# Finer-grained hand-over of the last row pair's squares between the tensor, scalar and vector engines in the output layer norm

A Trainium2 kernel in raw Bass, reviewed for correctness before it was run.

## The reference

~~~python
import numpy as np
import jax
import jax.numpy as jnp
def _softmax(x, axis=-1):
    return jax.nn.softmax(x, axis=axis)
def _gelu(x):
    return jax.nn.gelu(x, approximate=True)
def _silu(x):
    return jax.nn.silu(x)
def _sigmoid(x):
    return jax.nn.sigmoid(x)
def _layernorm(x, axis=-1, eps=1e-05):
    m = jnp.mean(x, axis=axis, keepdims=True)
    v = jnp.var(x, axis=axis, keepdims=True)
    return (x - m) / jnp.sqrt(v + eps)
def _scatter_add(tgt, idx, src, axis=0):
    return tgt.at[idx].add(src)
def _segment_sum(src, seg, n):
    return jax.ops.segment_sum(src, seg, n)
kernel_name = 'mk_adj_preln_d1_adj_r2_b00a43'
def setup_inputs(seed: int=0):
    np.random.seed(seed)
    _w = jnp.asarray
    def _rec_inputs():
        import jax
        import jax.numpy as jnp
        _gk = jax.random.key(seed)
        x = 0.0001732 + 1 * jax.random.normal(jax.random.fold_in(_gk, 1), (5120, 64), jnp.float32)
        _a = jax.random.bernoulli(jax.random.fold_in(_gk, 2), 0.00078125, (5120, 5120))
        _af = _a.astype(jnp.float32)
        _af = _af * jax.random.uniform(jax.random.fold_in(_gk, 3), (5120, 5120), jnp.float32, 0.05, 0.02)
        adj = _af
        return (x, adj)
    x, adj = _rec_inputs()
    def _L0_gnn_setup():
        import jax, jax.numpy as jnp
        import numpy as np
        N_USERS = 2048
        N_ITEMS = 3072
        EMB = 64
        LN_EPS = 1e-05
        key = jax.random.key(seed)
        ks = jax.random.split(key, 10)
        N = N_USERS + N_ITEMS
        ego = jax.random.normal(ks[0], (N, EMB), jnp.float32)
        adj = (jax.random.uniform(ks[1], (N, N), jnp.float32) < 0.01).astype(jnp.float32) * 0.02
        xav = float(np.sqrt(6.0 / (EMB + EMB)))
        W_u = jax.random.uniform(ks[2], (EMB, EMB), jnp.float32, -xav, xav)
        W_i = jax.random.uniform(ks[3], (EMB, EMB), jnp.float32, -xav, xav)
        diag_u = jax.random.uniform(ks[4], (N_USERS,), jnp.float32, 0.99, 1.01)
        diag_i = jax.random.uniform(ks[5], (N_ITEMS,), jnp.float32, 0.99, 1.01)
        par_u = jax.random.uniform(ks[6], (2,), jnp.float32, 0.0, 0.99)
        par_i = jax.random.uniform(ks[7], (2,), jnp.float32, 0.0, 0.99)
        ln_gamma = jnp.ones((EMB,), jnp.float32)
        ln_beta = jnp.zeros((EMB,), jnp.float32)
        return {'ego_embeddings': ego, 'adj': adj, 'W_u': W_u, 'diag_u': diag_u, 'par_u': par_u, 'W_i': W_i, 'diag_i': diag_i, 'par_i': par_i, 'ln_gamma': ln_gamma, 'ln_beta': ln_beta}
    _L0_gnn_all = _L0_gnn_setup()
    _L0_gnn_in = {k: v for k, v in _L0_gnn_all.items() if k in ('W_u', 'diag_u', 'par_u', 'W_i', 'diag_i', 'par_i', 'ln_gamma', 'ln_beta')}
    del _L0_gnn_all
    return {'x': x, 'adj': adj, 'L0_gnn_W_u': _L0_gnn_in['W_u'], 'L0_gnn_diag_u': _L0_gnn_in['diag_u'], 'L0_gnn_par_u': _L0_gnn_in['par_u'], 'L0_gnn_W_i': _L0_gnn_in['W_i'], 'L0_gnn_diag_i': _L0_gnn_in['diag_i'], 'L0_gnn_par_i': _L0_gnn_in['par_i'], 'L0_gnn_ln_gamma': _L0_gnn_in['ln_gamma'], 'L0_gnn_ln_beta': _L0_gnn_in['ln_beta']}
def reference(x, adj, L0_gnn_W_u, L0_gnn_diag_u, L0_gnn_par_u, L0_gnn_W_i, L0_gnn_diag_i, L0_gnn_par_i, L0_gnn_ln_gamma, L0_gnn_ln_beta):
    import jax
    import jax.numpy as jnp
    def _L0_gnn_ref(ego_embeddings, adj, W_u, diag_u, par_u, W_i, diag_i, par_i, ln_gamma, ln_beta):
        import jax, jax.numpy as jnp
        import numpy as np
        N_USERS = 2048
        N_ITEMS = 3072
        EMB = 64
        LN_EPS = 1e-05
        nu = diag_u.shape[0]
        res = ego_embeddings
        ego_u = ego_embeddings[:nu]
        ego_i = ego_embeddings[nu:]
        u = par_u[0] * par_u[1] * (diag_u[:, None] * ego_u @ W_u) + ego_u
        i = par_i[0] * par_i[1] * (diag_i[:, None] * ego_i @ W_i) + ego_i
        e = jnp.concatenate([u, i], axis=0)
        h = adj @ (adj.T @ e)
        mu = jnp.mean(h, axis=-1, keepdims=True)
        var = jnp.var(h, axis=-1, keepdims=True)
        out = (h - mu) * jax.lax.rsqrt(var + LN_EPS) * ln_gamma + ln_beta + res
        return out
    h = jnp.maximum(_layernorm(x, axis=-1), 0.0)
    x = x + _L0_gnn_ref(h, adj, L0_gnn_W_u, L0_gnn_diag_u, L0_gnn_par_u, L0_gnn_W_i, L0_gnn_diag_i, L0_gnn_par_i, L0_gnn_ln_gamma, L0_gnn_ln_beta)
    return x
_drawn_inputs = setup_inputs
def setup_inputs(seed=0):
    import zlib
    import numpy as np
    out = dict(_drawn_inputs(seed))
    spreads = {'L0_gnn_ln_gamma': (1.0, 0.2), 'L0_gnn_ln_beta': (0.0, 0.1)}
    factors = {'L0_gnn_diag_u': 8.0, 'L0_gnn_W_i': 2.767, 'L0_gnn_diag_i': 8.0}
    for name, (base, spread) in spreads.items():
        noise = np.random.default_rng([zlib.crc32(name.encode()), seed]).standard_normal(out[name].shape)
        drawn = base * np.exp(spread * noise) if base else spread * noise
        out[name] = jnp.asarray(drawn.astype(out[name].dtype))
    for name, factor in factors.items():
        out[name] = (out[name] * factor).astype(out[name].dtype)
    return out
~~~

## The kernel before

This version passed the check below.

~~~python
import concourse.bass as bass
from concourse import mybir
from contextlib import ExitStack
def gnn_layer_kernel(nc, x, adj, W_u, diag_u, par_u, W_i, diag_i, par_i, gamma, beta, out):
    fp32 = mybir.dt.float32
    ALU = mybir.AluOpType
    ACT = mybir.ActivationFunctionType
    AX = mybir.AxisListType
    P = 128
    Q = 32
    NQ = P // Q
    N, D = x.shape
    BANK = 512
    ROWS = BANK
    GROUPS = N // ROWS
    PAIRS = GROUPS // 2
    RB = ROWS // P
    WIDTH = 2 * BANK
    PANELS = N // WIDTH
    BLOCKS = WIDTH // P
    SEG = WIDTH // NQ
    BY_PE = (4, 3, 3)
    BY_DVE = (2, 2, 2)
    EARLY_UNITS = (3, 4, 4)
    UNIT = BLOCKS // 2
    UNITS = tuple(groups * BLOCKS // UNIT for groups in BY_DVE)
    RETAINED = tuple(pe + dve for pe, dve in zip(BY_PE, BY_DVE))
    HELD_TILES = BLOCKS // 2
    RING = 6
    PLACES = 2 * RING // UNIT
    EARLY = 4
    FIRST_LAG = 3
    USER_GROUPS = diag_u.shape[0] // ROWS
    USER_PAIRS = USER_GROUPS // 2
    USER_BLOCKS = USER_GROUPS * RB
    ALL_BLOCKS = GROUPS * RB
    UB = 2 * RB
    EPS = 1e-5
    ctx = ExitStack()
    with ctx:
        def sb(name, shape, dt=fp32):
            return ctx.enter_context(nc.sbuf_tensor(name, shape, dt))
        def pb(name, shape, dt=fp32):
            return ctx.enter_context(nc.psum_tensor(name, shape, dt))
        def sem(name):
            return ctx.enter_context(nc.semaphore(name))
        panel = sb("panel", [P, GROUPS, RB * WIDTH])
        x_sb = sb("x_sb", [P, ALL_BLOCKS, D])
        e_sb = sb("e_sb", [P, ALL_BLOCKS, D])
        at_ring = sb("at_ring", [P, RING, 2, ROWS])
        tT_sb = sb("tT_sb", [D, WIDTH])
        t_blocks = sb("t_blocks", [P, BLOCKS, D])
        t_strided = sb("t_strided", [P, BLOCKS, D])
        ident = sb("ident", [P, P])
        w_blk = sb("w_blk", [P, 2, P])
        c_blk = sb("c_blk", [P, P])
        cg_blk = sb("cg_blk", [P, P])
        diag_sb = sb("diag_sb", [P, ALL_BLOCKS])
        par_sb = sb("par_sb", [P, 2, 2])
        par_product = sb("par_product", [P, 2, 1])
        gamma_sb = sb("gamma_sb", [P, D])
        beta_sb = sb("beta_sb", [P, D])
        eps_sb = sb("eps_sb", [P, 1])
        ones_sb = sb("ones_sb", [P, 1])
        root_warm = sb("root_warm", [P, 1])
        stats = sb("stats", [P, 2 * PAIRS, 5, UB])
        h_ps = [pb(f"h_ps{k}", [P, BANK]) for k in range(PAIRS)]
        tT_ps = pb("tT_ps", [P, BANK])
        tr_ps = [pb(f"tr_ps{k}", [P, BANK]) for k in range(2)]
        x_in = [sem(f"x_in{u}") for u in range(PAIRS)]
        diag_in = sem("diag_in")
        affine_in = sem("affine_in")
        w_in = sem("w_in")
        w_zeroed = sem("w_zeroed")
        eps_ready = sem("eps_ready")
        ones_ready = sem("ones_ready")
        ident_ready = sem("ident_ready")
        c_ready = sem("c_ready")
        centred = sem("centred")
        squared = sem("squared")
        summed = sem("summed")
        rooted = sem("rooted")
        normed = sem("normed")
        root_warmed = sem("root_warmed")
        ego_ready = sem("ego_ready")
        ego_turned = sem("ego_turned")
        egoT_ready = sem("egoT_ready")
        y_ready = sem("y_ready")
        res_summed = sem("res_summed")
        res_ready = sem("res_ready")
        e_ready = sem("e_ready")
        h_zeroed = sem("h_zeroed")
        natural_in = [sem(f"natural_in{g}") for g in range(GROUPS)]
        second_in = [sem(f"second_in{g}") for g in range(GROUPS)]
        t_summed = sem("t_summed")
        tr_filled = sem("tr_filled")
        tr_emptied = sem("tr_emptied")
        tT_ready = sem("tT_ready")
        t_turned = sem("t_turned")
        t_ready = sem("t_ready")
        at_filled = sem("at_filled")
        at_used = sem("at_used")
        unit_turned = sem("unit_turned")
        unit_back = sem("unit_back")
        h_summed = sem("h_summed")
        hT_ready = sem("hT_ready")
        h_turned = sem("h_turned")
        out_ready = sem("out_ready")
        last_out_ready = sem("last_out_ready")
        out_normed = sem("out_normed")
        out_scaled = sem("out_scaled")
        stored = sem("stored")
        vstep = sem("vstep")
        pstep = sem("pstep")
        LAST = PANELS - 1
        def of_panel(values, p):
            return (values[0] if p == 0 else values[2]) if isinstance(p, int) else values[1]
        def by_pe(p):
            return of_panel(BY_PE, p)
        def units(p):
            return of_panel(UNITS, p)
        def retained(p):
            return by_pe(p) + of_panel(BY_DVE, p)
        def full_pairs(p):
            return retained(p) // 2
        def before(p, values):
            return 0 if isinstance(p, int) and p == 0 else p * values[1] + (values[0] - values[1])
        def tiles_before(p):
            return before(p, [groups * BLOCKS for groups in BY_PE])
        def units_before(p):
            return before(p, UNITS)
        def pairs_before(p):
            return before(p, [groups // 2 for groups in RETAINED])
        def entries_before(p):
            return before(p, [(PAIRS - groups // 2) * BLOCKS for groups in RETAINED])
        def seconds_before(p, g):
            return before(p, [16 * NQ * int(g >= groups) for groups in RETAINED])
        def slot_natural(g):
            return panel[:, g, :].rearrange("p (r c) -> p r c", r=RB)
        def slot_columns(g, b):
            return slot_natural(g)[:, :, b * P:(b + 1) * P]
        def slots_second(k, b, halves):
            pair = panel[:, 2 * k + halves.start:2 * k + halves.stop, :].rearrange("p g (m c b) -> p (g m) c b", c=Q, b=BLOCKS)
            return pair[:, :, :, b]
        def unit_of(p, j):
            return by_pe(p) + j * UNIT // BLOCKS, j * UNIT % BLOCKS
        def unit_tiles(j):
            j = j % PLACES
            return at_ring[:, :, :, :].rearrange("p e h i -> p (e h) i")[:, j * UNIT:(j + 1) * UNIT, :]
        def work(g, k):
            return panel[:, g, k * BANK:(k + 1) * BANK]
        def rows64(ap):
            return ap.rearrange("p (n d) -> p n d", d=D)
        def by_group(bank):
            return bank[:, :].rearrange("p (r h d) -> p h r d", h=2, d=D)
        def per_row(ap):
            return ap.rearrange("p (n o) -> p n o", o=1).to_broadcast([P, UB, D])
        def per_column(ap):
            return ap.rearrange("p (o d) -> p o d", o=1).to_broadcast([P, UB, D])
        def unit(t, u):
            return t[:, u * UB:(u + 1) * UB, :]
        def load_natural(eng, g, p):
            src = adj[g * ROWS:(g + 1) * ROWS, bass.ds(p * WIDTH, WIDTH)]
            eng.dma_start(slot_natural(g), src.rearrange("(p r) c -> p r c", p=P)).then_inc(natural_in[g], 16)
        def load_second(eng, g, p, quadrants):
            for q in quadrants:
                src = adj[g * ROWS:(g + 1) * ROWS, bass.ds(p * WIDTH + q * SEG, SEG)]
                dst = panel[q * Q:(q + 1) * Q, g, :].rearrange("p (m c) -> p m c", c=SEG)
                eng.dma_start(dst, src.rearrange("(m p) c -> p m c", p=Q)).then_inc(second_in[g], 16)
        EGO_SLOT = GROUPS - 1
        OUT_SLOT = 0
        block = ctx.enter_context(nc.Block())
        @block.sync
        def _(sp):
            def load_x(u):
                src = x[u * 2 * ROWS:(u + 1) * 2 * ROWS, :].rearrange("(g p r) d -> p g (r d)", p=P, r=RB)
                dst = unit(x_sb, u).rearrange("p (g r) d -> p g (r d)", r=RB)
                sp.dma_start(dst, src).then_inc(x_in[u], 16)
            load_x(0)
            load_natural(sp, 0, 0)
            sp.wait_ge(w_zeroed, 1)
            for s, W in enumerate((W_u, W_i)):
                for half in range(2):
                    sp.dma_start(w_blk[half * D:(half + 1) * D, s, half * D:(half + 1) * D], W[:, :]).then_inc(w_in, 16)
            for u in range(1, PAIRS):
                load_x(u)
            for g in range(1, GROUPS):
                if g == EGO_SLOT:
                    sp.wait_ge(e_ready, PAIRS)
                load_natural(sp, g, 0)
            def second_loads(p):
                for g in range(retained(p), GROUPS):
                    sp.wait_ge(t_summed, p * GROUPS + (g + 1))
                    load_second(sp, g, p, range(0, NQ // 2))
            def next_natural_loads(p):
                for g in range(GROUPS):
                    if g < 2 * full_pairs(p):
                        sp.wait_ge(h_summed, pairs_before(p) + (g // 2 + 1))
                    elif g < retained(p):
                        sp.wait_ge(at_used, entries_before(p) + BLOCKS)
                    else:
                        sp.wait_ge(at_filled, entries_before(p) + (g // 2 - full_pairs(p) + 1) * BLOCKS)
                    load_natural(sp, g, p + 1)
            second_loads(0)
            next_natural_loads(0)
            with sp.Fori(1, LAST) as p:
                second_loads(p)
                next_natural_loads(p)
            second_loads(LAST)
            for k in range(PAIRS):
                if k < PAIRS - 1:
                    sp.wait_ge(out_ready, k + 1)
                for half in range(2):
                    if k == PAIRS - 1:
                        sp.wait_ge(last_out_ready, half + 1)
                    g = 2 * k + half
                    dst = out[g * ROWS:(g + 1) * ROWS, :].rearrange("(p r) d -> p (r d)", p=P)
                    src = x_sb[:, g * RB:(g + 1) * RB, :].rearrange("p r d -> p (r d)")
                    sp.dma_start(dst, src).then_inc(stored, 16)
            sp.wait_ge(stored, 16 * 2 * PAIRS)
        @block.gpsimd
        def _(pool):
            pool.memset(w_blk[:, :, :], 0.0).then_inc(w_zeroed, 1)
            pool.memset(ident[:, :], 0.0).then_inc(pstep, 1)
            pool.memset(ones_sb[:, :], 1.0).then_inc(ones_ready, 1)
            pool.wait_ge(pstep, 1)
            pool.affine_select(out=ident[:, :], in_=ident[:, :], compare_op=ALU.not_equal, fill=1.0,
                               base=0, pattern=[[-1, P]], channel_multiplier=1).then_inc(ident_ready, 1)
            for u in range(PAIRS):
                pool.wait_ge(ego_ready, u + 1)
                pool.tensor_tensor(unit(x_sb, u), unit(x_sb, u), unit(e_sb, u), ALU.add).then_inc(res_summed, 1)
            def units_back(p):
                for j in range(units(p)):
                    g, b = unit_of(p, j)
                    if b == 0:
                        pool.wait_ge(t_summed, p * GROUPS + (g + 1))
                    pool.wait_ge(unit_turned, units_before(p) + (j + 1))
                    dst = slot_natural(g)[:, :, b * P:(b + UNIT) * P].rearrange("c s (b i) -> c b s i", i=P)
                    src = unit_tiles(j).rearrange("c b (s i) -> c b s i", i=P)
                    one = ones_sb[:, :].rearrange("p (b s i) -> p b s i", b=1, s=1).to_broadcast([P, UNIT, RB, P])
                    pool.tensor_tensor(dst, src, one, ALU.mult).then_inc(unit_back, 1)
            pool.wait_ge(ones_ready, 1)
            units_back(0)
            pool.wait_ge(affine_in, 16 * 2)
            for u in range(PAIRS):
                pool.wait_ge(res_summed, u + 1)
                pool.tensor_tensor(unit(x_sb, u), unit(x_sb, u), per_column(beta_sb[:, :]),
                                   ALU.add).then_inc(res_ready, 1)
            pool.memset(c_blk[:, :], 0.0).then_inc(pstep, 1)
            pool.wait_ge(pstep, 2)
            for half in range(2):
                pool.memset(c_blk[half * D:(half + 1) * D, half * D:(half + 1) * D], -1.0 / D).then_inc(pstep, 1)
            pool.wait_ge(pstep, 4)
            pool.wait_ge(ident_ready, 1)
            pool.tensor_tensor(c_blk[:, :], c_blk[:, :], ident[:, :], ALU.add).then_inc(pstep, 1)
            pool.wait_ge(pstep, 5)
            pool.tensor_tensor(cg_blk[:, :].rearrange("p (h d) -> p h d", h=2),
                               c_blk[:, :].rearrange("p (h d) -> p h d", h=2),
                               gamma_sb[:, :].rearrange("p (o d) -> p o d", o=1).to_broadcast([P, 2, D]),
                               ALU.mult).then_inc(c_ready, 1)
            with pool.Fori(1, LAST) as p:
                units_back(p)
            units_back(LAST)
            for k in range(PAIRS - 1):
                c = rows64(work(OUT_SLOT, k % 2))
                pool.wait_ge(out_normed, 2 * k + 2)
                pool.tensor_tensor(c, c, per_column(gamma_sb[:, :]), ALU.mult).then_inc(out_scaled, 1)
                pool.wait_ge(out_scaled, k + 1)
                pool.tensor_tensor(unit(x_sb, k), unit(x_sb, k), c, ALU.add).then_inc(out_ready, 1)
        @block.scalar
        def _(act):
            for n, par in enumerate((par_u, par_i)):
                act.dma_start(par_sb[:, n, :], par.rearrange("(o n) -> o n", o=1).to_broadcast([P, 2])).then_inc(diag_in, 16)
            for blocks, diag in ((slice(0, USER_BLOCKS), diag_u), (slice(USER_BLOCKS, ALL_BLOCKS), diag_i)):
                act.dma_start(diag_sb[:, blocks].rearrange("p (g r) -> p g r", r=RB),
                              diag.rearrange("(g p r) -> p g r", p=P, r=RB)).then_inc(diag_in, 16)
            act.wait_ge(eps_ready, 1)
            nc.scalar.activation(root_warm[:, :], eps_sb[:, :], ACT.Sqrt).then_inc(root_warmed, 1)
            def squares(n):
                act.wait_ge(centred, n + 1)
                slot = EGO_SLOT if n < PAIRS else OUT_SLOT
                nc.scalar.activation(work(slot, 2 + n % 2), work(slot, n % 2), ACT.Square).then_inc(squared, 1)
            def root(n):
                act.wait_ge(summed, n + 1)
                nc.scalar.activation(stats[:, n, 3, :], stats[:, n, 2, :], ACT.Sqrt,
                                     bias=eps_sb[:, 0:1], scale=1.0 / D).then_inc(rooted, 1)
            def egoT_copy(u):
                act.wait_ge(ego_turned, u + 1)
                if u >= 2:
                    act.wait_ge(y_ready, u - 1)
                nc.scalar.activation(work(EGO_SLOT, 4 + u % 2), h_ps[u][:, :], ACT.Copy).then_inc(egoT_ready, 1)
            squares(0)
            for u in range(PAIRS):
                if 1 <= u < PAIRS - 1:
                    squares(u + 1)
                root(u)
                act.wait_ge(normed, u + 1)
                nc.scalar.activation(unit(e_sb, u), rows64(work(EGO_SLOT, u % 2)), ACT.Relu).then_inc(ego_ready, 1)
                egoT_copy(u)
                if u == 0:
                    squares(1)
            for t, v in ((gamma_sb, gamma), (beta_sb, beta)):
                act.dma_start(t[:, :], v.rearrange("(o n) -> o n", o=1).to_broadcast([P, D])).then_inc(affine_in, 16)
            def slot_back(p, g, blocks=range(BLOCKS)):
                for b in blocks:
                    n = g * BLOCKS + b
                    act.wait_ge(tr_filled, tiles_before(p) + (n + 1))
                    src = tr_ps[n % 2][:, :].rearrange("c (r s p) -> c s p r", r=RB, s=RB)
                    dst = slot_columns(g, b).rearrange("c s (p r) -> c s p r", r=RB)
                    nc.scalar.activation(dst, src, ACT.Copy).then_inc(tr_emptied, 1)
            def load_second_half(p, g):
                act.wait_ge(t_summed, p * GROUPS + (g + 1))
                load_second(act, g, p, range(NQ // 2, NQ))
            def panel_of_act(p):
                held_back = by_pe(p) - 1
                for g in range(held_back):
                    slot_back(p, g)
                slot_back(p, held_back, range(HELD_TILES))
                for g in range(retained(p), GROUPS - 1):
                    load_second_half(p, g)
                act.wait_ge(t_summed, p * GROUPS + GROUPS)
                nc.scalar.activation(tT_sb[:, BANK:WIDTH], tT_ps[D:P, :], ACT.Copy).then_inc(tT_ready, 1)
                slot_back(p, held_back, range(HELD_TILES, BLOCKS))
                load_second_half(p, GROUPS - 1)
            panel_of_act(0)
            with act.Fori(1, LAST) as p:
                panel_of_act(p)
            panel_of_act(LAST)
            def squares_h(k):
                n = PAIRS + k
                act.wait_ge(h_turned, k + 1)
                for half in range(2):
                    for r in range(RB):
                        j = half * RB + r
                        last = nc.scalar.activation(work(OUT_SLOT, 2)[:, j * D:(j + 1) * D],
                                                    by_group(tr_ps[k % 2])[:, half, r, :], ACT.Square,
                                                    accum_out=stats[:, n, 2, j:j + 1])
                last.then_inc(squared, 1)
                act.wait_ge(squared, n + 1)
                nc.scalar.activation(stats[:, n, 3, :], stats[:, n, 2, :], ACT.Sqrt,
                                     bias=eps_sb[:, 0:1], scale=1.0 / D).then_inc(rooted, 1)
            def hT_copy(k):
                if k < full_pairs(LAST):
                    act.wait_ge(h_summed, pairs_before(LAST) + (k + 1))
                else:
                    act.wait_ge(at_used, entries_before(LAST) + (k - full_pairs(LAST) + 1) * BLOCKS)
                if k >= 2:
                    act.wait_ge(h_turned, k - 1)
                nc.scalar.activation(work(OUT_SLOT, 4 + k % 2), h_ps[k][:, :], ACT.Copy).then_inc(hT_ready, 1)
            hT_copy(0)
            for k in range(1, PAIRS):
                squares_h(k - 1)
                hT_copy(k)
            n = 2 * PAIRS - 1
            act.wait_ge(h_turned, PAIRS)
            for half in range(2):
                dst = work(OUT_SLOT, 3).rearrange("p (h r d) -> p h r d", h=2, d=D)[:, half, :, :]
                nc.scalar.activation(dst, by_group(tr_ps[(PAIRS - 1) % 2])[:, half, :, :],
                                     ACT.Square).then_inc(squared, 1)
            act.wait_ge(summed, PAIRS + 2)
            nc.scalar.activation(stats[:, n, 3, :], stats[:, n, 2, :], ACT.Sqrt,
                                 bias=eps_sb[:, 0:1], scale=1.0 / D).then_inc(rooted, 1)
        @block.vector
        def _(dve):
            chain = [0]
            def link(ins):
                chain[0] += 1
                ins.then_inc(vstep, 1)
                dve.wait_ge(vstep, chain[0])
            nc.vector.memset(eps_sb[:, :], EPS).then_inc(eps_ready, 1)
            def centre(n, src, dst):
                link(nc.vector.reduce_sum(stats[:, n, 0, :], src, axis=AX.X))
                link(nc.vector.tensor_scalar(stats[:, n, 1, :], stats[:, n, 0, :], -1.0 / D, None, ALU.mult))
                nc.vector.tensor_tensor(dst, src, per_row(stats[:, n, 1, :]), ALU.add).then_inc(centred, 1)
            def square_sum(n, slot):
                dve.wait_ge(squared, n + 1)
                nc.vector.reduce_sum(stats[:, n, 2, :], rows64(work(slot, 2 + n % 2)), axis=AX.X).then_inc(summed, 1)
            def norm(n, slot):
                dve.wait_ge(rooted, n + 1)
                link(nc.vector.reciprocal(stats[:, n, 4, :], stats[:, n, 3, :]))
                c = rows64(work(slot, n % 2))
                return nc.vector.tensor_tensor(c, c, per_row(stats[:, n, 4, :]), ALU.mult)
            def e_rows(u):
                dve.wait_ge(y_ready, u + 1)
                y = rows64(h_ps[u][:, :])
                scaled = rows64(work(EGO_SLOT, 6))
                if u:
                    dve.wait_ge(e_ready, u)
                link(nc.vector.tensor_tensor(scaled, y, per_row(diag_sb[:, u * UB:(u + 1) * UB]), ALU.mult))
                dve.wait_ge(res_summed, u + 1)
                nc.vector.tensor_tensor(unit(e_sb, u), unit(e_sb, u), scaled, ALU.add).then_inc(e_ready, 1)
                nc.vector.memset(h_ps[u][:, :], 0.0).then_inc(h_zeroed, 1)
            def centre_x(u):
                dve.wait_ge(x_in[u], 16)
                if u >= 2:
                    dve.wait_ge(ego_ready, u - 1)
                centre(u, unit(x_sb, u), rows64(work(EGO_SLOT, u % 2)))
            centre_x(0)
            square_sum(0, EGO_SLOT)
            norm(0, EGO_SLOT).then_inc(normed, 1)
            dve.wait_ge(diag_in, 16 * 4)
            link(nc.vector.tensor_tensor(par_product[:, :, :], par_sb[:, :, 0:1], par_sb[:, :, 1:2], ALU.mult))
            for n, blocks in enumerate((slice(0, USER_BLOCKS), slice(USER_BLOCKS, ALL_BLOCKS))):
                link(nc.vector.tensor_scalar(diag_sb[:, blocks], diag_sb[:, blocks], par_product[:, n, :],
                                             None, ALU.mult))
            def turn_units(p, some):
                for j in some:
                    g, b = unit_of(p, j)
                    if j == 0 and not (isinstance(p, int) and p == 0):
                        dve.wait_ge(at_used, entries_before(p))
                    if j >= PLACES:
                        dve.wait_ge(unit_back, units_before(p) + (j + 1 - PLACES))
                    if b == 0:
                        dve.wait_ge(natural_in[g], p * 16 + 16)
                    for rows in range(NQ):
                        for cols in range(NQ):
                            src = slot_natural(g)[rows * Q:(rows + 1) * Q, :, b * P:(b + UNIT) * P]
                            src = src.rearrange("p r (b q c) -> p b r q c", b=UNIT, q=NQ)[:, :, :, cols, :]
                            dst = unit_tiles(j)[cols * Q:(cols + 1) * Q, :, :]
                            dst = dst.rearrange("c b (q j r) -> c b r q j", q=NQ, r=RB)[:, :, :, rows, :]
                            turned = nc.vector.transpose(dst, src)
                    turned.then_inc(unit_turned, 1)
            centre_x(1)
            e_rows(0)
            for u in range(1, PAIRS):
                if u + 1 < PAIRS:
                    centre_x(u + 1)
                square_sum(u, EGO_SLOT)
                norm(u, EGO_SLOT).then_inc(normed, 1)
                if u >= 2:
                    e_rows(u - 1)
            def take_tT(p):
                dve.wait_ge(t_summed, p * GROUPS + GROUPS)
                nc.vector.tensor_copy(tT_sb[:, 0:BANK], tT_ps[0:D, :]).then_inc(tT_ready, 1)
                take_t(p, 0, t_blocks)
            def take_t(p, n, t):
                dve.wait_ge(t_turned, 2 * p + (n + 1))
                nc.vector.tensor_copy(t[:, :, :], rows64(tT_ps[:, :])).then_inc(t_ready, 1)
            def wait_second(p, g):
                dve.wait_ge(second_in[g], seconds_before(p, g) + 16 * NQ)
            def second_halves(p, k):
                return slice(max(retained(p) - 2 * k, 0), 2)
            def wait_pair(p, k):
                for half in range(second_halves(p, k).start, 2):
                    wait_second(p, 2 * k + half)
            def turn_second(p, k, b, halves):
                n = (k - full_pairs(p)) * BLOCKS + b
                if n >= RING:
                    dve.wait_ge(at_used, entries_before(p) + (n + 1 - RING))
                turned = nc.vector.transpose(at_ring[:, n % RING, halves, :].rearrange("p g (m c) -> p (g m) c", c=Q),
                                             slots_second(k, b, halves))
                if halves.stop == 2:
                    turned.then_inc(at_filled, 1)
            def panel_of_dve(p):
                early = of_panel(EARLY_UNITS, p)
                if isinstance(p, int) and p == 0:
                    turn_units(0, range(1))
                    e_rows(PAIRS - 1)
                    turn_units(0, range(1, early))
                else:
                    turn_units(p, range(early))
                take_tT(p)
                turn_units(p, range(early, units(p)))
                dve.wait_ge(unit_back, units_before(p) + units(p))
                for k in range(full_pairs(p), PAIRS):
                    wait_pair(p, k)
                    for b in range(BLOCKS):
                        if (k, b) == (full_pairs(p), EARLY):
                            take_t(p, 1, t_strided)
                        turn_second(p, k, b, second_halves(p, k))
            panel_of_dve(0)
            with dve.Fori(1, LAST) as p:
                panel_of_dve(p)
            def scaled_rows(n, bank, half, dst):
                rstd = stats[:, n, 4, half * RB:(half + 1) * RB].rearrange("p (r o) -> p r o", o=1)
                return nc.vector.tensor_tensor(dst.rearrange("p (h r) d -> p h r d", h=2)[:, half, :, :],
                                               by_group(bank)[:, half, :, :], rstd.to_broadcast([P, RB, D]), ALU.mult)
            def norm_h(k):
                n = PAIRS + k
                dve.wait_ge(rooted, n + 1)
                link(nc.vector.reciprocal(stats[:, n, 4, :], stats[:, n, 3, :]))
                if k >= 2:
                    dve.wait_ge(out_ready, k - 1)
                for half in range(2):
                    scaled_rows(n, tr_ps[k % 2], half, rows64(work(OUT_SLOT, k % 2))).then_inc(out_normed, 1)
            turn_units(LAST, range(EARLY_UNITS[2]))
            take_tT(LAST)
            turn_units(LAST, range(EARLY_UNITS[2], units(LAST)))
            dve.wait_ge(unit_back, units_before(LAST) + units(LAST))
            for k in range(full_pairs(LAST), PAIRS - 1):
                wait_pair(LAST, k)
                for b in range(BLOCKS):
                    if (k, b) == (PAIRS - 3, BLOCKS - 2):
                        norm_h(0)
                    if (k, b) == (full_pairs(LAST), EARLY):
                        take_t(LAST, 1, t_strided)
                    turn_second(LAST, k, b, second_halves(LAST, k))
            norm_h(1)
            for half in range(2):
                wait_second(LAST, GROUPS - 2 + half)
                for b in range(RING // 2):
                    turn_second(LAST, PAIRS - 1, b, slice(half, half + 1))
            for b in range(RING // 2, BLOCKS):
                if b == BLOCKS - 2:
                    norm_h(2)
                turn_second(LAST, PAIRS - 1, b, slice(0, 2))
            norm_h(3)
            n = 2 * PAIRS - 1
            for half in range(2):
                dve.wait_ge(squared, n + 1 + half)
                nc.vector.reduce_sum(stats[:, n, 2, half * RB:(half + 1) * RB],
                                     rows64(work(OUT_SLOT, 3))[:, half * RB:(half + 1) * RB, :],
                                     axis=AX.X).then_inc(summed, 1)
            dve.wait_ge(rooted, n + 1)
            link(nc.vector.reciprocal(stats[:, n, 4, :], stats[:, n, 3, :]))
            dve.wait_ge(h_turned, PAIRS + 1)
            dve.wait_ge(res_ready, PAIRS)
            for half in range(2):
                last = scaled_rows(n, tT_ps, half, rows64(work(OUT_SLOT, 6)))
            link(last)
            for half in range(2):
                g = GROUPS - 2 + half
                nc.vector.tensor_tensor(x_sb[:, g * RB:(g + 1) * RB, :], x_sb[:, g * RB:(g + 1) * RB, :],
                                        rows64(work(OUT_SLOT, 6))[:, half * RB:(half + 1) * RB, :],
                                        ALU.add).then_inc(last_out_ready, 1)
        @block.tensor
        def _(pe):
            def turn_ego(u):
                pe.wait_ge(ego_ready, u + 1)
                for j in range(RB):
                    last = nc.tensor.transpose(h_ps[u][:, j * P:(j + 1) * P],
                                               e_sb[:, u * UB + 2 * j:u * UB + 2 * j + 2, :], ident[:, :])
                last.then_inc(ego_turned, 1)
            def times_W(u):
                pe.wait_ge(egoT_ready, u + 1)
                for j in range(RB):
                    last = nc.tensor.matmul(h_ps[u][:, j * P:(j + 1) * P],
                                            work(EGO_SLOT, 4 + u % 2)[:, j * P:(j + 1) * P],
                                            w_blk[:, 0 if u < USER_PAIRS else 1, :], start=True, stop=True)
                last.then_inc(y_ready, 1)
            def turn_tiles(p, g, blocks):
                for b in blocks:
                    n = g * BLOCKS + b
                    if n >= 2:
                        pe.wait_ge(tr_emptied, tiles_before(p) + (n - 1))
                    for rb in range(RB):
                        last = nc.tensor.transpose(tr_ps[n % 2][:, rb * P:(rb + 1) * P],
                                                   slot_columns(g, b)[:, rb, :], ident[:, :])
                    last.then_inc(tr_filled, 1)
            def tiles_beside(p, g):
                if 1 <= g < by_pe(p):
                    return g - 1, range(BLOCKS)
                if g == by_pe(p):
                    return g - 1, range(HELD_TILES)
                return None, ()
            def sum_t(p, g, turned, blocks):
                pe.wait_ge(natural_in[g], p * 16 + 16)
                for rb in range(RB):
                    for half in range(2):
                        last = nc.tensor.matmul(tT_ps[half * D:(half + 1) * D, :], e_sb[:, g * RB + rb, :],
                                                slot_natural(g)[:, rb, half * BANK:(half + 1) * BANK],
                                                start=(g == 0 and rb == 0),
                                                stop=(g == GROUPS - 1 and rb == RB - 1))
                    if rb == RB - 1:
                        last.then_inc(t_summed, 1)
                    turn_tiles(p, turned, blocks[len(blocks) * rb // RB:len(blocks) * (rb + 1) // RB])
            def turn_t(columns):
                for b in range(BLOCKS):
                    last = nc.tensor.transpose(tT_ps[:, b * D:(b + 1) * D], columns(b), ident[0:D, 0:D])
                last.then_inc(t_turned, 1)
            def finish_t(p):
                held_back = by_pe(p) - 1
                turn_tiles(p, held_back, range(HELD_TILES, HELD_TILES + 1))
                pe.wait_ge(tT_ready, 2 * p + 2)
                turn_tiles(p, held_back, range(HELD_TILES + 1, HELD_TILES + 2))
                turn_t(lambda b: tT_sb[:, b * P:(b + 1) * P])
                turn_tiles(p, held_back, range(HELD_TILES + 2, BLOCKS))
            def rows_of_h(k):
                pe.wait_ge(hT_ready, k + 1)
                if k >= 2:
                    pe.wait_ge(out_normed, 2 * (k - 1))
                if k == 0:
                    pe.wait_ge(c_ready, 1)
                rows = work(OUT_SLOT, 4 + k % 2).rearrange("d (p r) -> d r p", r=RB)
                for matrix, bank in ((c_blk, tr_ps[k % 2]), (cg_blk, tT_ps))[:1 if k < PAIRS - 1 else 2]:
                    for rb in range(RB):
                        last = nc.tensor.matmul(bank[:, rb * P:(rb + 1) * P], rows[:, rb, :], matrix[:, :],
                                                start=True, stop=True)
                    last.then_inc(h_turned, 1)
            def sum_h(p, k, between=None):
                if k == 0:
                    pe.wait_ge(t_ready, 2 * p + 1)
                if k == full_pairs(p):
                    pe.wait_ge(t_ready, 2 * p + 2)
                if 2 * k < by_pe(p):
                    pe.wait_ge(tr_emptied, tiles_before(p) + min(2 * k + 2, by_pe(p)) * BLOCKS)
                if by_pe(p) < 2 * k + 2 and 2 * k < retained(p):
                    groups = min(2 * k + 2, retained(p)) - by_pe(p)
                    pe.wait_ge(unit_back, units_before(p) + groups * BLOCKS // UNIT)
                for b in range(BLOCKS):
                    if b == BLOCKS // 2 and between is not None:
                        rows_of_h(between)
                    n = (k - full_pairs(p)) * BLOCKS + b
                    if k >= full_pairs(p):
                        pe.wait_ge(at_filled, entries_before(p) + (n + 1))
                    for half in range(2):
                        if 2 * k + half < retained(p):
                            t, tile = t_blocks, slot_columns(2 * k + half, b)
                        else:
                            t, tile = t_strided, at_ring[:, n % RING, half, :]
                        last = nc.tensor.matmul(h_ps[k][half * D:(half + 1) * D, :], t[:, b, :], tile,
                                                start=False, stop=True, skip_group_check=True)
                    if k >= full_pairs(p):
                        last.then_inc(at_used, 1)
                if k < full_pairs(p):
                    last.then_inc(h_summed, 1)
                if k == 0:
                    turn_t(lambda b: tT_sb[:, :].rearrange("d (c b) -> d c b", b=BLOCKS)[:, :, b])
            pe.wait_ge(ident_ready, 1)
            turn_ego(0)
            pe.wait_ge(w_in, 16 * 4)
            times_W(0)
            for g in range(GROUPS):
                if 1 <= g < PAIRS:
                    turn_ego(g)
                if g == 1:
                    times_W(1)
                if g % 2 == 0:
                    pe.wait_ge(e_ready, g // 2 + 1)
                sum_t(0, g, *tiles_beside(0, g - FIRST_LAG))
                if 2 <= g < PAIRS:
                    times_W(g)
            finish_t(0)
            pe.wait_ge(h_zeroed, PAIRS)
            for k in range(PAIRS):
                sum_h(0, k)
            def panel_t(p):
                for g in range(GROUPS):
                    sum_t(p, g, *tiles_beside(p, g))
                finish_t(p)
            with pe.Fori(1, LAST) as p:
                panel_t(p)
                for k in range(PAIRS):
                    sum_h(p, k)
            panel_t(LAST)
            for k in range(PAIRS):
                sum_h(LAST, k, k - 1 if k else None)
            rows_of_h(PAIRS - 1)
_INS = ['x', 'adj', 'L0_gnn_W_u', 'L0_gnn_diag_u', 'L0_gnn_par_u', 'L0_gnn_W_i', 'L0_gnn_diag_i',
        'L0_gnn_par_i', 'L0_gnn_ln_gamma', 'L0_gnn_ln_beta']
_OUTS = [((5120, 64), 'float32')]
def kernel(**inputs):
    import numpy as _np
    import concourse.bacc as _bacc
    from concourse import mybir as _mybir
    from concourse.bass_utils import run_bass_kernel_spmd as _run
    nc = _bacc.Bacc("TRN2", target_bir_lowering=False, num_devices=1,
                    dynamic_dma_scratch_size=1024)
    arrays, args = {}, []
    for name in _INS:
        a = _np.ascontiguousarray(inputs[name])
        arrays[f"in_{name}_dram"] = a
        args.append(nc.dram_tensor(f"in_{name}_dram", a.shape, _mybir.dt.from_np(a.dtype), kind="ExternalInput").ap())
    for i, (shape, dtype) in enumerate(_OUTS):
        dt = _mybir.dt.from_np(_np.dtype(dtype))
        args.append(nc.dram_tensor(f"out_{i}_dram", shape, dt, kind="ExternalOutput").ap())
    gnn_layer_kernel(nc, *args)
    r = _run(nc, [arrays], core_ids=[0])
    return r.results[0]["out_0_dram"]
~~~

## The change

The tail of the kernel is a serial chain: centring matmuls for the last pair, squares on the scalar engine, sums on the vector engine, then root and scaling. This version splits that chain by row blocks instead of by group, so the scalar engine squares row blocks 0 and 1 as soon as their two matmuls finish, while the tensor engine computes blocks 2 and 3. An extra `h_turned` increment marks the midpoint, the vector engine's sums follow the same split, and its wait for the gamma-scaled copy rises by one to match.

~~~diff
--- before.py
+++ after.py
@@ -168,8 +168,11 @@
                 dst = panel[q * Q:(q + 1) * Q, g, :].rearrange("p (m c) -> p m c", c=SEG)
                 eng.dma_start(dst, src.rearrange("(m p) c -> p m c", p=Q)).then_inc(second_in[g], 16)
         EGO_SLOT = GROUPS - 1
         OUT_SLOT = 0
+        last_squares = work(OUT_SLOT, 3).rearrange("p (h r d) -> p h r d", h=2, d=D)
+        def last_part(ap, part):
+            return ap[:, :, part * (RB // 2):(part + 1) * (RB // 2)]
         block = ctx.enter_context(nc.Block())
         @block.sync
         def _(sp):
             def load_x(u):
@@ -351,12 +354,11 @@
             for k in range(1, PAIRS):
                 squares_h(k - 1)
                 hT_copy(k)
             n = 2 * PAIRS - 1
-            act.wait_ge(h_turned, PAIRS)
-            for half in range(2):
-                dst = work(OUT_SLOT, 3).rearrange("p (h r d) -> p h r d", h=2, d=D)[:, half, :, :]
-                nc.scalar.activation(dst, by_group(tr_ps[(PAIRS - 1) % 2])[:, half, :, :],
+            for part in range(2):
+                act.wait_ge(h_turned, PAIRS + part)
+                nc.scalar.activation(last_part(last_squares, part), last_part(by_group(tr_ps[(PAIRS - 1) % 2]), part),
                                      ACT.Square).then_inc(squared, 1)
             act.wait_ge(summed, PAIRS + 2)
             nc.scalar.activation(stats[:, n, 3, :], stats[:, n, 2, :], ACT.Sqrt,
                                  bias=eps_sb[:, 0:1], scale=1.0 / D).then_inc(rooted, 1)
@@ -505,16 +507,15 @@
                     norm_h(2)
                 turn_second(LAST, PAIRS - 1, b, slice(0, 2))
             norm_h(3)
             n = 2 * PAIRS - 1
-            for half in range(2):
-                dve.wait_ge(squared, n + 1 + half)
-                nc.vector.reduce_sum(stats[:, n, 2, half * RB:(half + 1) * RB],
-                                     rows64(work(OUT_SLOT, 3))[:, half * RB:(half + 1) * RB, :],
-                                     axis=AX.X).then_inc(summed, 1)
+            for part in range(2):
+                dve.wait_ge(squared, n + 1 + part)
+                nc.vector.reduce_sum(last_part(stats[:, n, 2, :].rearrange("p (h r) -> p h r", h=2), part),
+                                     last_part(last_squares, part), axis=AX.X).then_inc(summed, 1)
             dve.wait_ge(rooted, n + 1)
             link(nc.vector.reciprocal(stats[:, n, 4, :], stats[:, n, 3, :]))
-            dve.wait_ge(h_turned, PAIRS + 1)
+            dve.wait_ge(h_turned, PAIRS + 2)
             dve.wait_ge(res_ready, PAIRS)
             for half in range(2):
                 last = scaled_rows(n, tT_ps, half, rows64(work(OUT_SLOT, 6)))
             link(last)
@@ -585,8 +586,10 @@
                 for matrix, bank in ((c_blk, tr_ps[k % 2]), (cg_blk, tT_ps))[:1 if k < PAIRS - 1 else 2]:
                     for rb in range(RB):
                         last = nc.tensor.matmul(bank[:, rb * P:(rb + 1) * P], rows[:, rb, :], matrix[:, :],
                                                 start=True, stop=True)
+                        if k == PAIRS - 1 and matrix is c_blk and rb == RB // 2 - 1:
+                            last.then_inc(h_turned, 1)
                     last.then_inc(h_turned, 1)
             def sum_h(p, k, between=None):
                 if k == 0:
                     pe.wait_ge(t_ready, 2 * p + 1)
~~~

## The check

The check is the build for the chip, then a run in the instruction-level simulator with its race detector on. The run must end, and the outputs must be finite and agree with the reference within bounds. The ways it can end:

A. it passes
B. a data race: two accesses to the same memory (SBUF, PSUM or DRAM) that nothing orders, a PSUM bank conflict among them
C. a semaphore race: a wait that different increments can meet, or an increment or clear that is not ordered with a wait and can change what the wait sees
D. deadlock or hang: instructions wait on each other for ever, whether the build finds the cycle, the simulator stops, or the run times out
E. NaN or inf turns up in an output or on the way
F. wrong values: finite, but they differ from the reference by more than the check allows
G. a read of memory that was never written or still holds another tile's data, or an access out of bounds
H. the build refuses the kernel: no space, an operand or instruction that the hardware rules do not allow, or a check of the builder such as low-precision accumulation
I. the chip stops the program with an error

## The review, before the run

Constants: GROUPS = 10, PAIRS = 5, RB = 4, UB = 8. Each `pb` tensor is [128, 512] fp32, which is exactly one PSUM bank, and the eight of them fill PSUM.

**PSUM bank `tr_ps[0]`, last pair (least trust).** `rows_of_h(4)` issues four matmuls into `bank[:, rb * P:(rb + 1) * P]` with `bank` = `tr_ps[0]`. The new line `if k == PAIRS - 1 and matrix is c_blk and rb == RB // 2 - 1` increments `h_turned` after rb = 1, so it goes from 4 to 5. The scalar engine's `act.wait_ge(h_turned, PAIRS + part)` passes at 5 for part 0. It then reads `last_part(by_group(tr_ps[0]), 0)`, which is columns 0–255 on all 128 partitions.

The tensor engine waits for nothing before rb = 2 and rb = 3, which write columns 256–511 of the same bank on the same partitions. Nothing orders that read against those two writes. The bytes are disjoint, so the values would be right if only addresses counted.

The Trainium skill's PSUM page says otherwise: two engines on one bank and 32-partition quadrant at once collide, even at disjoint columns, and the hardware does not arbitrate. All four quadrants are shared here. The overlap is also the purpose of the change, because rb = 2 follows rb = 1 directly on the tensor queue.

The earlier code never did this. Its increment came after rb = 3, and the work that then overlapped the squares was the `cg_blk` matmuls into `tT_ps`, another bank. Elsewhere banks also change hands whole: `tr_filled`/`tr_emptied` cover whole tiles, and `egoT_ready` and `y_ready` cover whole banks. The two concurrent reads of `tT_ps` use partitions 0–63 and 64–127, so their quadrants differ. The version that passed is therefore no evidence that a column split of a bank is accepted.

**`h_turned` counts.** Pairs 0–3 give 4, and the last pair gives 5, 6 and 7. Scalar waits are 5 and 6. The vector wait `PAIRS + 2` = 7 covers the `cg_blk` product. `squares_h` waits for at most 4 and `hT_copy` for at most 3. Only the tensor engine increments it, in program order. No increment doubles up, since `last` has moved to rb = 3 by the second one. Safe.

**`squared` and `summed`.** `squared` is 9 before the tail, and the vector waits of 10 and 11 match two increments. `summed` is 5 + 2 = 7 = `PAIRS + 2`. Safe, and no cycle of waits.

**SBUF `last_squares`.** Part 0 covers columns h·256 + 0..127, part 1 covers h·256 + 128..255. The vector sum of part 0 can overlap the scalar write of part 1, but the bytes are disjoint. The ranges interleave, as `slot_columns` tiles already do between tensor reads and scalar writes. Slot 0 is free by then, since `hT_copy(0)` waited for `h_summed`. Safe.

**Indices and shapes.** `by_group` gives [P, 2, 4, 64], and r in 0..1 is exactly what rb = 0, 1 produced. The sums land at `stats` index h·4 + r, as in `squares_h`. Input [P, 2, 2, 64] reduces to [P, 2, 2]. `slot_back` already gives the scalar engine four-dimensional patterns. Every element of `stats[:, n, 2, :]` is written before the root.

**`tT_ps` and `tr_ps` reuse.** `rows_of_h(4)` waits for `out_normed` ≥ 6, so `norm_h(2)` has left `tr_ps[0]`. `t_ready` was awaited before `tT_ps` is overwritten. Safe.

**Numerics.** The arithmetic is the same in a different order of issue.

One suspicion stays open: the part 0 square reads `tr_ps[0]` while matmuls still write that bank. Waiting for 6 before both parts would close it, as would putting the two halves in different banks.

A 0.15, B 0.78, C 0.01, D 0.01, E 0.01, F 0.01, G 0.01, H 0.01, I 0.01

Forecast: B.

## The result

The version failed with a data race.

~~~text
PsumBankConflict: PSUM bank conflict (core 0): Activation READ(tr_ps0) and the earlier PE WRITE(tr_ps0) both use PSUM bank 6, partitions 0-31, and nothing orders them: the earlier instruction is PE instruction #1452 and engine Activation is only synchronized with PE instructions through #1450. Two engines may not access one 2048-byte PSUM bank within the same 32-partition quadrant at the same time, reads included and whether or not their bytes overlap (here partitions 0-127 on PE and 0-127 on Activation): the bank is one single-ported RAM per partition and the hardware does not arbitrate. On trn2 the NEFF runs to completion and NRT reports TRAINIUM_NC_ERROR_TYPE_PSUM_COLLISION (NRT_EXEC_COMPLETED_WITH_ERR, code 1004), a colliding read can return corrupted data and a colliding Activation or DVE write is mostly dropped; measured for every pairing of a PE write, an Activation read or write and a DVE read or write in one block, clean across quadrants and across banks. Order the two with a semaphore wait, or put them on different banks. (neuron-cc's scheduler fences such pairs, in a pass concourse does not run; Tile serializes the accesses to each PSUM bank.)
Prior Instruction I-2622 :  PE Matmult out=[dt.float32@tr_ps0_set+384:[[512, 128], [1, 128]]] in=[dt.float32@c_blk_set:[[128, 128], [1, 128]], dt.float32@panel_set+2051:[[40960, 128], [4, 128]]] start_tensor_calc=True stop_tensor_calc=True tile_size=(128, 128) tile_position=(0, 0)  update:S[h_turned]++1
Current Instruction I-826 : ACT Activation wait:S[h_turned]>=5 out=[dt.float32@panel_set+1536:[[40960, 128], [256, 2], [1, 128]]] in=[dt.float32@tr_ps0_set:[[512, 128], [64, 2], [128, 2], [1, 64]], 0, 1, 0] func=ActivationFunctionType.Square  update:S[squared]++1
~~~

## The repair

A later version passed the same check. Against the failing version:

~~~diff
--- before.py
+++ after.py
@@ -170,6 +170,7 @@
         EGO_SLOT = GROUPS - 1
         OUT_SLOT = 0
         last_squares = work(OUT_SLOT, 3).rearrange("p (h r d) -> p h r d", h=2, d=D)
+        last_bank = (tr_ps[(PAIRS - 1) % 2], h_ps[0])
         def last_part(ap, part):
             return ap[:, :, part * (RB // 2):(part + 1) * (RB // 2)]
         block = ctx.enter_context(nc.Block())
@@ -357,7 +358,7 @@
             n = 2 * PAIRS - 1
             for part in range(2):
                 act.wait_ge(h_turned, PAIRS + part)
-                nc.scalar.activation(last_part(last_squares, part), last_part(by_group(tr_ps[(PAIRS - 1) % 2]), part),
+                nc.scalar.activation(last_part(last_squares, part), last_part(by_group(last_bank[part]), part),
                                      ACT.Square).then_inc(squared, 1)
             act.wait_ge(summed, PAIRS + 2)
             nc.scalar.activation(stats[:, n, 3, :], stats[:, n, 2, :], ACT.Sqrt,
@@ -585,10 +586,12 @@
                 rows = work(OUT_SLOT, 4 + k % 2).rearrange("d (p r) -> d r p", r=RB)
                 for matrix, bank in ((c_blk, tr_ps[k % 2]), (cg_blk, tT_ps))[:1 if k < PAIRS - 1 else 2]:
                     for rb in range(RB):
+                        if k == PAIRS - 1 and matrix is c_blk:
+                            bank = last_bank[rb * 2 // RB]
+                            if rb == RB // 2:
+                                last.then_inc(h_turned, 1)
                         last = nc.tensor.matmul(bank[:, rb * P:(rb + 1) * P], rows[:, rb, :], matrix[:, :],
                                                 start=True, stop=True)
-                        if k == PAIRS - 1 and matrix is c_blk and rb == RB // 2 - 1:
-                            last.then_inc(h_turned, 1)
                     last.then_inc(h_turned, 1)
             def sum_h(p, k, between=None):
                 if k == 0:
~~~

## Which parts matter

Each of these was run through the same check:

- only the part of the repair at lines 173 to 173 (from `def last_part(ap, part):`) of the failing version: failed with a data race, as before
- the repair without its part at lines 360 to 360 (from `nc.scalar.activation(last_part(last_squares, part), last_part(by_group`) of the failing version: gave wrong values ("output 0 (5120, 64): relative error 1.663e-01 (under 2e-2 is asked for); farthest at (4102, 25): 35.18239974975586 for 8.923260688781738")
- the repair without its part at lines 588 to 591 (from `last = nc.tensor.matmul(bank[:, rb * P:(rb + 1) * P], rows[:, rb, :], `) of the failing version: failed with a data race, as before

## Why

**The fault.** The change hands half of a PSUM bank to the scalar engine while the tensor engine may still be writing the other half. The deciding lines are on the tensor side in `rows_of_h`:

`if k == PAIRS - 1 and matrix is c_blk and rb == RB // 2 - 1:` followed by `last.then_inc(h_turned, 1)`

and on the scalar side:

`act.wait_ge(h_turned, PAIRS + part)`

With PAIRS = 5 and RB = 4, pairs 0 to 3 bring `h_turned` to 4. In the last pair (k = 4) the matmul rb = 1 raises it to 5, rb = 3 raises it to 6, and the last `cg_blk` matmul raises it to 7. The wait of part 0 is for 5, so it is ordered only after rb = 1.

All four `c_blk` matmuls of k = 4 write `tr_ps[0]`, one 2048-byte bank. The rb = 2 and rb = 3 matmuls carry no wait for the scalar engine's read.

**The message.** The printed PE instruction writes `tr_ps0_set+384`, which is 3 · 128, so it is rb = 3. It is numbered #1452, and Activation is synchronized through #1450, two matmuls earlier, which is rb = 1. The printed Activation has `wait:S[h_turned]>=5`, reads `tr_ps0_set` from column 0 in the pattern `[64, 2], [128, 2], [1, 64]`, and writes `panel_set+1536`, which is `work(OUT_SLOT, 3)`. That is the part 0 square, on columns 0 to 255. The bytes are disjoint, but the rule goes by bank and 32-partition quadrant, and both sides cover partitions 0 to 127. The message names only rb = 3; by the same count rb = 2 is unordered too.

**What the repair does.** Two parts do the work.

- `bank = last_bank[rb * 2 // RB]` sends rb = 0 and 1 to `tr_ps[0]` and rb = 2 and 3 to `h_ps[0]`. This removes the race: while part 0 reads `tr_ps[0]`, the tensor engine writes `h_ps[0]`, and while part 1 reads `h_ps[0]` it writes `tT_ps`. With this part left out, the data race is back.
- `last_part(by_group(last_bank[part]), part)` makes part 1 read where rb = 2 and 3 now land. Without it there is no race, but the values are wrong. Part 1 then squares columns of `tr_ps[0]` that k = 4 never wrote; by the code they hold pair 2's rows. The farthest element is in row 4102 = 4096 + 4 · 1 + 2, that is r = 2, one of part 1's row blocks.

The definition of `last_bank` is needed by both, but alone it still fails with the race. Moving the increment to just before rb = 2 attaches it to the same instruction, since `last` is still the rb = 1 matmul. It changes nothing by reading; no run separates it from the bank choice.

The cure is real: the overlap remains, but on separate banks. `h_ps[0]` is free by then, because `hT_copy(0)` is its last reader, and `pe.wait_ge(hT_ready, k + 1)` waits for all five copies.

The vector engine's `PAIRS + 2` wait, its split sums and `last_squares` stay unchanged in the passing version and are not at fault.

**Not settled.** Letting both parts wait for `h_turned` 6 in one bank is not run. Whether the read and the matmuls overlapped in simulated time is not shown, only that nothing orders them.

## On a chip

Yes, if the part 0 square reads the bank while the rb = 2 or rb = 3 matmul writes it. The Trainium skill's PSUM page reports that a TensorE write against a ScalarE read in one bank and quadrant raised the collision error on every execute of its overlapping-stream tests, disjoint columns included, with colliding reads mostly returning wrong data, which here would spoil the row sums of squares. No chip run of this kernel is shown, so how often the two meet in time is not known.

## The review in hindsight

The review forecast B and named the place the tool reported. The step that decided it was to ask what orders the part 0 read against rb = 2 and rb = 3, and to find only that `h_turned` reaches 5 after rb = 1: "Nothing orders that read against those two writes." It then judged the pair by bank and quadrant instead of by bytes, so the disjoint columns 0–255 and 256–511 did not close the question.

It also checked that the earlier version had never split a bank by columns between two engines: its overlapping work was the `cg_blk` product into `tT_ps`. The earlier pass therefore could not count in favour of the change.

Of the two cures it offered, putting the halves in different banks is the one that passed. Waiting for 6 before both parts is not run. The counts of `h_turned`, `squared` and `summed` and the index patterns it called safe hold in the passing version too. There is no real flaw to name.

## What to carry to other kernels

When a hand-over between engines is made finer, check whether the finer pieces still share a PSUM bank and a 32-partition quadrant; disjoint columns do not make concurrent access legal. Count which instruction the new semaphore value really covers, then list every later read or write of that bank by another engine that carries no wait for the reader. To keep such an overlap, put the pieces in different banks, check that the second bank's earlier readers and writers are done and that nothing still needs what it held, and redirect every reader: here a reader left on the old bank gave wrong values with no race reported.
